# Residual feed-forward layer on condition-mixed tokens, by seven block products

A Trainium2 kernel in raw Bass, and a series of changes to it. Each change is traced through the code, then its result is given.

For each of two passes the kernel mixes the tokens with condition matrices picked by `itok`, then computes two matrix products with a GELU between them and adds the result, with `b2`, to the input held in `acc`. Each matrix product is built from seven block products, and each of its operands is split by the scalar engine (`high1`, `high2`, `y_high`, `y1_high`) and the vector engine (`low1`, `low2`, `y_low`, `y1_low`) into two parts that the tensor engine multiplies in three matmuls. Apart from the `y` tiles, the operands go through rings of three `lhs` and three `rhs` buffers, the sums collect in the eight banks of `ps`, and GpSimd prepares the weight combinations of the first matrix product. The sync queue moves weights, hidden tiles and outputs between DRAM and hand-placed SBUF regions. All ordering between engines comes from explicit semaphores such as `lhs_lo`, `rhs_lo`, `step_done`, `tile_done` and `acc_added`.

## The inputs

The reference program's inputs, by name, type and shape:

~~~text
x: float32 [32, 64, 1024]
itok_B_0_15: int32 [32]
L0_cond_weights: float32 [16, 64, 64]
L0_ffn_inter_w: float32 [1024, 4096]
L0_ffn_inter_b: float32 [4096]
L0_ffn_output_w: float32 [4096, 1024]
L0_ffn_output_b: float32 [1024]
~~~

## The kernel

This version passes the check below.

~~~python
from contextlib import ExitStack
import concourse.bass as bass
from concourse import mybir
F32 = mybir.dt.float32
F32R = mybir.dt.float32r
I32 = mybir.dt.int32
ALU = mybir.AluOpType
ACT = mybir.ActivationFunctionType
P = 128
BANK = 512
KIB = 1024
BASE = 1152
PRODUCTS = 7
FRESH = (0, 1, 5)
ROLE = (0, 1, 0, 1, 0, 1, 0)
def build(nc, x, itok, cond_w, w1, b1, w2, b2, out):
    B, C, D = x.shape
    SETS = cond_w.shape[0]
    F = w1.shape[1]
    PER = P // C
    PASSES = 2
    TILES = B // PER // PASSES
    KB = D // P
    KH = KB // 2
    GROUP = 512
    NG = F // GROUP
    PAIRS = 2 * NG
    CHUNKS = 2 * PRODUCTS
    S1STEPS = NG * CHUNKS
    S2STEPS = PAIRS * PRODUCTS
    STEPS = S1STEPS + S2STEPS
    RING = 3
    LAG = 5
    WARM = 15
    HRING = 4
    TB = 4
    assert (PER, TILES, KB, NG, PASSES) == (2, 8, 8, 8, 2)
    x_tok = x.rearrange("(h j s) c t -> h (s c) j t", h=PASSES, s=PER)
    out_tok = out.rearrange("(h j s) c t -> h (s c) j t", h=PASSES, s=PER)
    cond_sets = cond_w.rearrange("s c d -> c s d")
    w1_v = w1.rearrange("(k p) f -> p k f", p=P)
    w2_v = w2.rearrange("(g k b p) d -> k b p g d", k=2, b=2, p=P)
    h_mem = nc.dram_tensor("h_mem", [PASSES, PRODUCTS, NG, P, 2 * BANK], F32, kind="Internal").ap()
    y_raw_mem = nc.dram_tensor("y_raw_mem", [KH, P, 4, BANK], F32, kind="Internal").ap()
    y_mem = nc.dram_tensor("y_mem", [PRODUCTS, P, 2, KH, BANK], F32, kind="Internal").ap()
    with ExitStack() as ctx:
        def at(name, kib, shape, dt=F32):
            return nc.alloc_sbuf_tensor_at(name, [P, *shape], dt, offset=BASE + int(kib * KIB))
        def sem(name):
            return ctx.enter_context(nc.semaphore(name))
        W11 = at("W11", 0, [PAIRS, BANK])
        W12 = at("W12", 32, [PAIRS, BANK])
        W22 = at("W22", 64, [PAIRS, BANK])
        W21 = at("W21", 96, [PAIRS, BANK])
        y = [at(f"y{i}", 16 * i, [2, KH, BANK], F32R) for i in range(PRODUCTS)]
        y_whole = {i: at(f"y_whole{i}", 16 * i + 8, [KH, BANK]) for i in (2, 3, 4, 5, 6)}
        b11 = t1_y = y_whole[2]
        b22 = y_whole[3]
        b12 = t3_y = y_whole[4]
        b21 = y_whole[5]
        t2_y = t4_y = y_whole[6]
        w1_raw = [at("w1_raw0", 112, [KB, GROUP]), at("w1_raw1", 128, [KB, GROUP])]
        c11, c12, c22, c21 = (at(n, 144 + 4 * i, [2, BANK]) for i, n in enumerate(("c11", "c12", "c22", "c21")))
        acc = at("acc", 128, [TILES, D])
        x1 = [at(f"x1_{j}", k, [D]) for j, k in enumerate((128, 132, 136, 140, 156, 216, 200, 184))]
        lhs = [at(f"lhs{i}", 160 + 4 * i, [2, BANK], F32R) for i in range(RING)]
        rhs = [at(f"rhs{i}", 172 + 4 * i, [2, BANK], F32R) for i in range(RING)]
        s4_w, s1_w, s2_w = (at(n, 172 + 4 * i, [KH, 2 * P]) for i, n in enumerate(("s4_w", "s1_w", "s2_w")))
        x0 = at("x0", 172, [TILES, D])
        y1_stage = [at(f"y1_stage{i}", 188 + 4 * i, [KB, P]) for i in range(2)]
        h_raw = [at(f"h_raw{i}", 184 + 4 * i, [2, BANK]) for i in range(HRING)]
        hs1, hs2, hs3, hs4 = (at(f"hs{i + 1}", 200 + 4 * i, [2, BANK]) for i in range(4))
        y1_in = at("y1_in", 184, [4, BANK])
        y1_out = [at(f"y1_out{i}", 192 + 4 * i, [2, BANK], F32R) for i in range(2)]
        cond_all = at("cond_all", 204, [SETS, C])[0:C]
        wdiag = at("wdiag", 208, [PASSES * TILES, P])
        b2_all = at("b2_all", 216, [D])
        b1_rows = at("b1_rows", 220, [P])
        b1_col = at("b1_col", 220.5, [F // P])
        ident = at("ident", 220.75, [F // P])
        itok_sb = at("itok_sb", 221, [B], I32)
        ones = at("ones", 96, [2 * P])
        table_ahead = at("table_ahead", 221.25, [8])
        ps = ctx.enter_context(nc.psum_tensor("ps", [P, 8, BANK], F32))
        itok_in = sem("itok_in")
        cond_in = sem("cond_in")
        b1_in = sem("b1_in")
        b2_in = sem("b2_in")
        x0_in = [sem(f"x0_in{j}") for j in range(TILES)]
        x0_half = sem("x0_half")
        x1_in = [sem(f"x1_in{j}") for j in range(TILES)]
        x_in = [sem(f"x_in{j}") for j in range(TILES)]
        w1_in = [[sem(f"w1_in{i}{k}") for k in range(2)] for i in range(2)]
        w2_in = {q: [sem(f"w2_in{q}{i}") for i in range(2)] for q in ("11", "12", "22", "21")}
        h_in = [sem(f"h_in{i}") for i in range(HRING)]
        y1_staged = [sem(f"y1_staged{i}") for i in range(2)]
        y1_back = sem("y1_back")
        y1_kept = [sem(f"y1_kept{i}") for i in range(2)]
        y_in = [sem(f"y_in{i}") for i in range(PRODUCTS)]
        c11_kept, c21_kept, c22_kept = sem("c11_kept"), sem("c21_kept"), sem("c22_kept")
        hs_kept = [sem(f"hs_kept{i + 1}") for i in range(4)]
        out_kept = [sem(f"out_kept{i}") for i in range(5)]
        out_done = sem("out_done")
        ones_made = sem("ones_made")
        wdiag_zero = sem("wdiag_zero")
        picked = [sem(f"picked_{e}") for e in ("pool", "act", "dve")]
        picked1 = sem("picked1")
        ident_zero = sem("ident_zero")
        ident_made = sem("ident_made")
        s_made = [sem(f"s_made{i + 1}") for i in range(4)]
        t_made = [sem(f"t_made{i + 1}") for i in range(4)]
        b1_turned = sem("b1_turned")
        cond_done = sem("cond_done")
        cond1_done = sem("cond1_done")
        step_done = sem("step_done")
        tile_done = sem("tile_done")
        kept_act = sem("kept_act")
        y1_taken = sem("y1_taken")
        y_hi = sem("y_hi")
        lhs_hi = sem("lhs_hi")
        rhs_hi = sem("rhs_hi")
        s1_copied = sem("s1_copied")
        p5_copied = sem("p5_copied")
        s2_copied = sem("s2_copied")
        c11_gelu, c12_gelu, c21_gelu, c22_gelu = (sem(f"{n}_gelu") for n in ("c11", "c12", "c21", "c22"))
        y1_hi = sem("y1_hi")
        b1_ready = sem("b1_ready")
        kept_dve = sem("kept_dve")
        y_t = sem("y_t")
        y_split = sem("y_split")
        lhs_lo = sem("lhs_lo")
        rhs_lo = sem("rhs_lo")
        c11_added, c12_added, c22_added = (sem(f"{n}_added") for n in ("c11", "c12", "c22"))
        hs_made = [sem(f"hs_made{i + 1}") for i in range(4)]
        b2_added = sem("b2_added")
        acc_added = sem("acc_added")
        y1_t = sem("y1_t")
        y1_split = sem("y1_split")
        block = ctx.enter_context(nc.Block())
        def blk(b):
            return slice(b * P, (b + 1) * P)
        def step1(h, g, c):
            return h * STEPS + g * CHUNKS + c
        def step2(h, j, q=0):
            return h * STEPS + S1STEPS + j * PAIRS + q
        def rhs_n(h, j, q=0):
            return h * S2STEPS + j * PAIRS + q
        def pair_of(j, q):
            return (q + PAIRS // 2) % PAIRS if j == PRODUCTS - 1 else q
        def bank1(h, g, role, p):
            return 4 * ((g + h) % 2) + 2 * role + p
        def bank2(h, j, tb):
            return 4 * ((ROLE[j] + h) % 2) + tb
        def w1_part(h, g, c):
            i, p = divmod(c, 2)
            raw = w1_raw[g % 2]
            lo, hi = slice(p * P, (p + 1) * P), slice((2 + p) * P, (3 + p) * P)
            return (raw[:, 0:KH, lo], s1_w[:, :, lo], s2_w[:, :, lo], s4_w[:, :, lo],
                    raw[:, 0:KH, hi], raw[:, KH:KB, lo], raw[:, KH:KB, hi])[i]
        def split1(s, part):
            return lhs[s % RING][:, part, :].rearrange("p (k f) -> p k f", k=KH)
        def w2_part(j, q):
            return (W11, W11, W11, W22, W12, W21, W21)[j][:, pair_of(j, q), :]
        def h_part(j, q):
            n = j * NG + q // 2
            return n % HRING, h_raw[n % HRING][:, q % 2, :]
        def y1_item(g, c):
            slot = 6 * (g - 1) + c // 2 - 1
            kb, i = divmod(slot, PRODUCTS + 2)
            return kb * PRODUCTS + i - 2 if 0 < g < NG - 1 and c in range(2, CHUNKS, 2) and i >= 2 else None
        BEHIND = (1, 1, 3, 3, 5, 5, 7, 9)
        def pick(engine, i):
            j, s = divmod(i, PER)
            which = engine.value_load(itok_sb[0:1, i:i + 1], min_val=0, max_val=SETS - 1)
            rows = slice(s * C, (s + 1) * C)
            return wdiag[rows, j:j + 1, rows], cond_all[:, bass.ds(which, 1), :]
        QUARTER = ((0, 0), (1, 1), (0, 1), (0, 1), (1, 1), (0, 0), (1, 0))
        @block.sync
        def _(sp):
            def load_w1(h, g):
                i = g % 2
                n = h * NG + g
                if n >= 2 and g >= 2:
                    sp.wait_ge(lhs_lo, step1(h, g - 2, CHUNKS))
                for k in range(2):
                    sp.dma_start(w1_raw[i][:, k * KH:(k + 1) * KH, :],
                                 w1_v[:, k * KH:(k + 1) * KH, g * GROUP:(g + 1) * GROUP]).then_inc(w1_in[i][k], 16)
            def keep(h, product, g, tile, done):
                sp.dma_start(h_mem[h, product, g], tile[:].rearrange("p b t -> p (b t)")).then_inc(done, 16)
            def keep_rest(h, g):
                n = h * NG + g + 1
                sp.wait_ge(hs_made[0], n)
                keep(h, 1, g, hs1, hs_kept[0])
                sp.wait_ge(c11_gelu, 2 * n)
                keep(h, 0, g, c11, c11_kept)
                if g == NG - 1:
                    load_h(h, HRING)
                if (h, g) == (0, 0):
                    for i in range(2):
                        sp.wait_ge(y1_staged[i], 32 * TB)
                    sp.dma_start(y1_in[:], y_raw_mem[0]).then_inc(y1_back, 16)
                sp.wait_ge(hs_made[2], n)
                keep(h, 4, g, hs3, hs_kept[2])
                sp.wait_ge(c21_gelu, 2 * n)
                keep(h, 5, g, c21, c21_kept)
                if g == NG - 1:
                    load_h(h, HRING + 1)
                sp.wait_ge(hs_made[1], n)
                keep(h, 2, g, hs2, hs_kept[1])
                sp.wait_ge(hs_made[3], n)
                keep(h, 3, g, hs4, hs_kept[3])
            def load_h(h, n):
                j, i = divmod(n, NG)
                g = (i + NG // 2) % NG if j == PRODUCTS - 1 else i
                kept = (c11_kept, hs_kept[0], hs_kept[1], hs_kept[3], hs_kept[2], c21_kept, c22_kept)[j]
                sp.wait_ge(kept, 16 * (h * NG + g + 1))
                if n >= HRING:
                    sp.wait_ge(lhs_lo, step2(h, 0, 2 * (n - HRING) + 2))
                elif h > 0:
                    sp.wait_ge(lhs_lo, step2(h - 1, PRODUCTS))
                else:
                    sp.wait_ge(y1_kept[n % 2], 16 * KH * PRODUCTS // 2)
                sp.dma_start(h_raw[n % HRING][:].rearrange("p b t -> p (b t)"), h_mem[h, j, g]).then_inc(h_in[n % HRING], 16)
            def load_w2(q, half):
                k, n = int(q[0]) - 1, int(q[1]) - 1
                tile = {"11": W11, "12": W12, "22": W22, "21": W21}[q]
                for b in range(2):
                    gs = slice(half * NG // 2, (half + 1) * NG // 2)
                    pairs = slice(half * NG + b, (half + 1) * NG, 2)
                    sp.dma_start(tile[:, pairs, :], w2_v[k, b][:, gs, n * BANK:(n + 1) * BANK]).then_inc(w2_in[q][half], 16)
            def keep_y1(item):
                kb, i = divmod(item, PRODUCTS)
                sp.wait_ge(y1_split, item + 1)
                sp.dma_start(y_mem[i][:, :, kb, :], y1_out[item % 2][:].bitcast(F32)).then_inc(y1_kept[item % 2], 16)
                if i == PRODUCTS - 1 and kb + 1 < KH:
                    sp.dma_start(y1_in[:], y_raw_mem[kb + 1]).then_inc(y1_back, 16)
            def load_x(h, j):
                sp.dma_start(acc[:, j, :], x_tok[h, :, j, :]).then_inc(x_in[j], 16)
            def store(h, j, done):
                m, n = QUARTER[j]
                cols = slice(n * BANK, (n + 1) * BANK)
                sp.dma_start(out_tok[h, :, 4 * m:4 * m + 4, cols], acc[:, 4 * m:4 * m + 4, cols]).then_inc(done, 16)
            def load_y(i):
                sp.dma_start(y[i][:].bitcast(F32), y_mem[i]).then_inc(y_in[i], 16)
            sp.dma_start(cond_all[:, 0:SETS // 2], cond_sets[:, 0:SETS // 2]).then_inc(cond_in, 16)
            sp.dma_start(x0[:, 0, 0:BANK], x_tok[0, :, 0, 0:BANK]).then_inc(x0_half, 16)
            sp.dma_start(x0[:, 0, BANK:D], x_tok[0, :, 0, BANK:D]).then_inc(x0_in[0], 16)
            for j in range(1, TILES):
                sp.dma_start(x0[:, j, :], x_tok[0, :, j, :]).then_inc(x0_in[j], 16)
            load_w1(0, 0)
            for j in range(TILES):
                if j == TILES - 2:
                    sp.wait_ge(cond_done, 2 * KB)
                sp.dma_start(x1[j][:], x_tok[1, :, j, :]).then_inc(x1_in[j], 16)
            for j in range(TILES):
                sp.wait_ge(y1_taken, 2 * (j + 1))
                n, cols = j // TB, blk(j % TB)
                for k in range(2):
                    sp.dma_start(y_raw_mem[:, :, 2 * k + n, cols].rearrange("k p t -> p k t"),
                                 y1_stage[j % 2][:, k * KH:(k + 1) * KH, :]).then_inc(y1_staged[j % 2], 16)
                if j == TB:
                    load_w1(0, 1)
            for h in range(PASSES):
                for g in range(NG):
                    if g + 1 < NG and (h, g) != (0, 0):
                        if (h, g) == (1, 0):
                            sp.wait_ge(out_kept[0], 16)
                            sp.wait_ge(out_kept[1], 16)
                        load_w1(h, g + 1)
                    if g > 0:
                        keep_rest(h, g - 1)
                    if (h, g) == (0, 2):
                        sp.dma_start(b2_all[:], b2.partition_broadcast(P)).then_inc(b2_in, 16)
                    if h == 0:
                        for c in range(CHUNKS):
                            if y1_item(g, c) is not None:
                                keep_y1(y1_item(g, c))
                    if g == NG - 1:
                        for n in range(HRING):
                            load_h(h, n)
                        sp.wait_ge(step_done, step1(h, g, 4))
                        for half in range(2):
                            load_w2("11", half)
                        sp.wait_ge(step_done, step1(h, g, 8))
                        for half in range(2):
                            load_w2("12", half)
                    sp.wait_ge(c22_gelu, 2 * (h * NG + g + 1))
                    keep(h, 6, g, c22, c22_kept)
                keep_rest(h, NG - 1)
                for n in range(HRING + 2, PRODUCTS * NG):
                    load_h(h, n)
                    if n == 6:
                        sp.wait_ge(lhs_lo, step1(h, NG - 1, CHUNKS))
                        for j in range(TB):
                            load_x(h, j)
                    if n == 7:
                        sp.wait_ge(c11_kept, 16 * (h + 1) * NG)
                        sp.wait_ge(c21_kept, 16 * (h + 1) * NG)
                        sp.wait_ge(c22_kept, 16 * (h + 1) * NG)
                        sp.wait_ge(hs_made[3], (h + 1) * NG)
                        for j in range(TB, TILES):
                            load_x(h, j)
                    if n == 8:
                        sp.wait_ge(step_done, step1(h, NG - 1, 12))
                        for half in range(2):
                            load_w2("22", half)
                    if n == 12:
                        sp.wait_ge(step_done, step1(h, NG - 1, CHUNKS))
                        for half in range(2):
                            load_w2("21", half)
                    if h == 0:
                        if n == 44:
                            sp.wait_ge(t_made[2], PAIRS)
                            sp.wait_ge(rhs_lo, rhs_n(h, 4))
                            load_y(4)
                            load_y(5)
                        if n == 46:
                            sp.wait_ge(rhs_lo, rhs_n(h, 5))
                            load_y(2)
                            load_y(3)
                        if n == 52:
                            sp.wait_ge(t_made[3], PAIRS)
                            load_y(0)
                            load_y(1)
                    if n == 45:
                        sp.wait_ge(b2_added, (h + 1) * TILES)
                        sp.wait_ge(acc_added, (h * PRODUCTS + 4) * 2)
                        store(h, 3, out_kept[0] if h == 0 else out_done)
                    if n == 47:
                        sp.wait_ge(acc_added, (h * PRODUCTS + 5) * 2)
                        store(h, 4, out_kept[2] if h == 0 else out_done)
                    if n == 54:
                        sp.wait_ge(acc_added, (h * PRODUCTS + 6) * 2)
                        store(h, 5, out_kept[1] if h == 0 else out_done)
                if h == 0:
                    sp.wait_ge(rhs_lo, rhs_n(h, 6, PAIRS // 2))
                    load_w1(1, 0)
                    m, n = QUARTER[6]
                    cols = slice(n * BANK, (n + 1) * BANK)
                    for u in range(2):
                        sp.wait_ge(acc_added, PRODUCTS * 2 - 1 + u)
                        rows = slice(4 * m + 2 * u, 4 * m + 2 * u + 2)
                        sp.dma_start(out_tok[0, :, rows, cols], acc[:, rows, cols]).then_inc(out_kept[3 + u], 16)
                    load_y(6)
            m, n = QUARTER[6]
            for tb in range(TB):
                sp.wait_ge(acc_added, (2 * PRODUCTS - 1) * 2 + tb + 1)
                cols = slice(n * BANK, (n + 1) * BANK)
                sp.dma_start(out_tok[1, :, 4 * m + tb, cols], acc[:, 4 * m + tb, cols]).then_inc(out_done, 16)
            for i in range(5):
                sp.wait_ge(out_kept[i], 16)
            sp.wait_ge(out_done, 16 * (3 + TB))
        @block.gpsimd
        def _(pool):
            pool.dma_start(itok_sb[0:1], itok.rearrange("(o b) -> o b", o=1)).then_inc(itok_in, 16)
            nc.gpsimd.memset(wdiag[0:C, :, C:P], 0.0).then_inc(wdiag_zero, 1)
            nc.gpsimd.memset(wdiag[C:P, :, 0:C], 0.0).then_inc(wdiag_zero, 1)
            nc.gpsimd.memset(ident[0:F // P], 0.0).then_inc(ident_zero, 1)
            pool.wait_ge(ident_zero, 1)
            nc.gpsimd.affine_select(out=ident[0:F // P], in_=ident[0:F // P], compare_op=ALU.not_equal, fill=1.0, base=0,
                                    pattern=[[-1, F // P]], channel_multiplier=1).then_inc(ident_made, 1)
            pool.wait_ge(itok_in, 16)
            pool.wait_ge(cond_in, 32)
            for i in range(0, TILES * PER, 3):
                to, of = pick(pool, i)
                nc.gpsimd.tensor_copy(to, of).then_inc(picked[0], 1)
            pool.wait_ge(picked[0], 6)
            def picks1(first_j, end_j):
                for i in range((TILES + first_j) * PER, (TILES + end_j) * PER):
                    to, of = pick(pool, i)
                    nc.gpsimd.tensor_copy(to, of).then_inc(picked1, 1)
                pool.wait_ge(picked1, end_j * PER)
            picks1(0, TILES)
            for h in range(PASSES):
                for g in range(NG):
                    n = h * NG + g
                    raw = w1_raw[g % 2]
                    a11, a12 = raw[:, 0:KH, 0:2 * P], raw[:, KH:KB, 0:2 * P]
                    a21, a22 = raw[:, 0:KH, 2 * P:4 * P], raw[:, KH:KB, 2 * P:4 * P]
                    for k in range(2):
                        pool.wait_ge(w1_in[g % 2][k], 16 * (n // 2 + 1))
                    if g > 0:
                        pool.wait_ge(lhs_lo, step1(h, g - 1, 4))
                    elif h > 0:
                        pool.wait_ge(step_done, step2(h - 1, PRODUCTS, -2))
                    else:
                        pool.wait_ge(cond_done, KB)
                        pool.wait_ge(lhs_lo, 2)
                    nc.gpsimd.tensor_tensor(s1_w[:], a21, a22, ALU.add).then_inc(s_made[0], 1)
                    if g > 0:
                        pool.wait_ge(lhs_lo, step1(h, g - 1, 6))
                    elif h > 0:
                        pool.wait_ge(step_done, step2(h - 1, PRODUCTS, -1))
                    else:
                        pool.wait_ge(lhs_lo, 4)
                    pool.wait_ge(s_made[0], n + 1)
                    nc.gpsimd.tensor_tensor(s2_w[:], s1_w[:], a11, ALU.subtract).then_inc(s_made[1], 1)
                    if g > 0:
                        pool.wait_ge(lhs_lo, step1(h, g - 1, 8))
                    elif h > 0:
                        pool.wait_ge(step_done, step2(h - 1, PRODUCTS))
                    else:
                        pool.wait_ge(lhs_lo, 6)
                    pool.wait_ge(s_made[1], n + 1)
                    nc.gpsimd.tensor_tensor(s4_w[:], a12, s2_w[:], ALU.subtract).then_inc(s_made[3], 1)
                    nc.gpsimd.tensor_tensor(a21, a11, a21, ALU.subtract).then_inc(s_made[2], 1)
        @block.tensor
        def _(pe):
            def cond(n):
                for j in range(n * TB, (n + 1) * TB):
                    pe.wait_ge(x0_in[j] if j else x0_half, 16)
                    for e in range(3):
                        pe.wait_ge(picked[e], len(range(e, PER * (j + 1), 3)))
                    for kb in range(KB):
                        if j == 0 and kb == KH:
                            pe.wait_ge(x0_in[0], 16)
                        if j == TB:
                            pe.wait_ge(kept_dve if kb % 2 else kept_act, kb // 2 + 1)
                        last = nc.tensor.matmul(ps[:, kb, blk(j - n * TB)], x0[:, j, blk(kb)], wdiag[:, j, :],
                                                start=True, stop=True)
                        if j == n * TB + TB - 1:
                            last.then_inc(cond_done, 1)
            def cond1(j):
                pe.wait_ge(x1_in[j], 16)
                pe.wait_ge(picked1, PER * (j + 1))
                if j == 1:
                    pe.wait_ge(b1_ready, 1)
                if j < 2:
                    pe.wait_ge(kept_act, KB)
                    pe.wait_ge(kept_dve, KB)
                else:
                    pe.wait_ge(y1_taken, 2 * (j - 1))
                for kb in range(KB):
                    last = nc.tensor.matmul(ps[:, 4 + 2 * (j % 2) + kb // KH, blk(kb % KH)], x1[j][:, blk(kb)],
                                            wdiag[:, TILES + j, :], start=True, stop=True)
                    if kb % KH == KH - 1:
                        last.then_inc(cond1_done, 1)
            def turn_b1():
                pe.wait_ge(b1_in, 16)
                pe.wait_ge(ident_made, 1)
                pe.wait_ge(kept_dve, KB)
                nc.tensor.matmul(ps[:, 7, 0:F // P], b1_rows[0:F // P], ident[0:F // P],
                                 start=True, stop=True).then_inc(b1_turned, 1)
            def first(h, g, c):
                i, p = divmod(c, 2)
                s, n = step1(h, g, c), h * NG + g
                bank = bank1(h, g, ROLE[i], p)
                if i == 0 and g >= 2:
                    pe.wait_ge(c21_gelu, 2 * (n - 2) + p + 1)
                elif i == 0 and h > 0:
                    pe.wait_ge(acc_added, (PRODUCTS if g else PRODUCTS - 1) * 2)
                elif i == 0 and g == 0:
                    pe.wait_ge(kept_dve if p else kept_act, KH + 1)
                elif i == 0:
                    pe.wait_ge(y1_taken, 2 * TILES)
                if i == 1 and h == 0 and g == 0:
                    pe.wait_ge(kept_dve if p else kept_act, KH + 2)
                if i == 1 and g >= 2:
                    pe.wait_ge(c11_added, 2 * (n - 2) + p + 1)
                if i == 2:
                    pe.wait_ge(s1_copied, 2 * n + p + 1)
                if i == 3:
                    pe.wait_ge(p5_copied, 2 * n + p + 1)
                if i == 4:
                    pe.wait_ge(s2_copied, 2 * n + p + 1)
                if i == 5:
                    pe.wait_ge(c12_added, 2 * n + p + 1)
                if i == 6:
                    pe.wait_ge(c22_added, 2 * n + p + 1)
                if g == 0 and p == 0:
                    if h > 0:
                        pe.wait_ge(y_in[i], 16)
                pe.wait_ge(lhs_lo, s + 1)
                hi, lo = split1(s, 0), split1(s, 1)
                for k in range(KH):
                    if (h, g, p) == (0, 0, 0) and k % 2 == 0:
                        pe.wait_ge(y_split, 2 * i + k // 2 + 1)
                    for u, (w, part) in enumerate(((hi, 0), (hi, 1), (lo, 0))):
                        last = nc.tensor.matmul(ps[:, bank, :], w[:, k, :], y[i][:, part, k, :],
                                                start=(i in FRESH and k == 0 and u == 0),
                                                stop=(k == KH - 1 and u == 2), skip_group_check=True)
                last.then_inc(step_done, 1)
            def second(h, j, q):
                s, r = step2(h, j, q), (j * PAIRS + q) % RING
                pe.wait_ge(lhs_lo, s + 1)
                pe.wait_ge(rhs_lo, rhs_n(h, j, q) + 1)
                for tb in range(TB):
                    if q == 0 and j >= 2 and tb % 2 == 0:
                        pe.wait_ge(acc_added, (h * PRODUCTS + j - 2) * 2 + tb // 2 + 1)
                    if q == 0 and j < 2 and tb == 0:
                        pe.wait_ge(c21_gelu, 2 * (h * NG + NG - 1 + j))
                        pe.wait_ge(c11_added, 2 * (h * NG + NG - 1 + j))
                    width = BANK if (h, j) != (PASSES - 1, PRODUCTS - 1) else BANK // 2 if q < PAIRS // 2 else BANK // 4
                    for u, (a, w) in enumerate(((0, 0), (0, 1), (1, 0))):
                        for n in range(0, BANK, width):
                            cols = slice(n, n + width)
                            last = nc.tensor.matmul(ps[:, bank2(h, j, tb), cols], lhs[s % RING][:, a, blk(tb)], rhs[r][:, w, cols],
                                                    start=(j in FRESH and q == 0 and u == 0),
                                                    stop=(q == PAIRS - 1 and u == 2), skip_group_check=True)
                    if step2(h, j, q) == PASSES * STEPS - 1:
                        last.then_inc(tile_done, 1)
                if step2(h, j, q) < PASSES * STEPS - 1:
                    last.then_inc(step_done, 1)
            pe.wait_ge(ones_made, 1)
            for i in range(WARM):
                nc.tensor.matmul(ps[:, i % 2, 0:P], ones[:, 0:P], ones[:, P:2 * P], start=True, stop=True)
            pe.wait_ge(wdiag_zero, 2)
            for n in range(2):
                cond(n)
            for h in range(PASSES):
                for g in range(NG):
                    for c in range(CHUNKS):
                        first(h, g, c)
                        if (h, g, c) == (0, 0, 0):
                            turn_b1()
                        if (h, g) == (0, 0):
                            for j in range(TILES):
                                if BEHIND[j] == c:
                                    cond1(j)
                for j in range(PRODUCTS):
                    for q in range(PAIRS):
                        second(h, j, q)
        @block.scalar
        def _(act):
            def y_keep(n):
                for kb in range(0, KB, 2):
                    act.wait_ge(cond_done, n * KB + kb + 1)
                    to = ((b11, b12), (b21, b22))[kb // KH][n]
                    nc.scalar.activation(to[:, kb % KH, :], ps[:, kb, :], ACT.Copy).then_inc(kept_act, 1)
            def y1_take(j):
                for k in range(2):
                    act.wait_ge(cond1_done, 2 * j + k + 1)
                    if j >= 2 and k == 0:
                        act.wait_ge(y1_staged[j % 2], 32 * (j // 2))
                    nc.scalar.activation(y1_stage[j % 2][:, k * KH:(k + 1) * KH, :].rearrange("p k t -> p (k t)"),
                                         ps[:, 4 + 2 * (j % 2) + k, :], ACT.Copy).then_inc(y1_taken, 1)
            def y_high(i):
                for u in range(2):
                    if i in (0, 3, 5):
                        act.wait_ge(kept_act, {0: u + 1, 3: KB, 5: KB}[i])
                        act.wait_ge(kept_dve, {0: u + 1, 3: KB, 5: KB}[i])
                    else:
                        act.wait_ge(y_t, 2 * (0, 1, 2, 0, 3, 0, 4)[i] + u - 1)
                    whole = (b11, t1_y, t2_y, b22, t3_y, b21, t4_y)[i]
                    half = slice(2 * u, 2 * u + 2)
                    nc.scalar.activation(y[i][:, 0, half, :], whole[:, half, :], ACT.Copy).then_inc(y_hi, 1)
            def high1(h, g, c):
                i, p = divmod(c, 2)
                s, n = step1(h, g, c), h * NG + g
                if s >= RING:
                    act.wait_ge(step_done, s - RING + 1)
                if i in (0, 5, 6):
                    act.wait_ge(w1_in[g % 2][i != 0], 16 * (n // 2 + 1))
                else:
                    act.wait_ge(s_made[(None, 0, 1, 3, 2)[i]], n + 1)
                nc.scalar.activation(split1(s, 0), w1_part(h, g, c), ACT.Copy).then_inc(lhs_hi, 1)
            def copy1(h, g, c, p, to, copied):
                act.wait_ge(step_done, step1(h, g, c) + 1)
                role = ROLE[c // 2]
                nc.scalar.activation(to[:, p, :], ps[:, bank1(h, g, role, p), :], ACT.Copy).then_inc(copied, 1)
            def gelu(g, m, p, tile, of, made):
                nc.scalar.activation(tile[:, p, :], of, ACT.Gelu_apprx_tanh,
                                     bias=b1_col[:, 4 * g + 2 * m + p:4 * g + 2 * m + p + 1]).then_inc(made, 1)
            def gelu_c11(h, g, p):
                act.wait_ge(c11_added, 2 * (h * NG + g) + p + 1)
                gelu(g, 0, p, c11, c11[:, p, :], c11_gelu)
            def gelu_c21(h, g, p):
                n = h * NG + g
                act.wait_ge(step_done, step1(h, g, 12 + p) + 1)
                if g > 0 and p == 0:
                    act.wait_ge(c21_kept, 16 * n)
                    act.wait_ge(hs_made[3], n)
                gelu(g, 1, p, c21, ps[:, bank1(h, g, 0, p), :], c21_gelu)
            def trail(h, g, c):
                if c == 0:
                    gelu_c11(h, g, 0)
                if c == 1:
                    gelu_c11(h, g, 1)
                    gelu_c21(h, g, 0)
                if c == 2:
                    gelu_c21(h, g, 1)
            def within(h, g, c):
                n = h * NG + g
                if c in (4, 5):
                    p = c - 4
                    if g > 0 and p == 0:
                        act.wait_ge(c11_kept, 16 * n)
                        act.wait_ge(hs_made[1], n)
                    if (h, g, p) == (1, 0, 0):
                        act.wait_ge(out_kept[2], 16)
                        act.wait_ge(out_kept[3], 16)
                    copy1(h, g, p, p, c11, s1_copied)
                if c in (6, 7):
                    p = c - 6
                    if g > 0 and p == 0:
                        act.wait_ge(c22_kept, 16 * n)
                    if (h, g, p) == (1, 0, 0):
                        act.wait_ge(out_kept[4], 16)
                    copy1(h, g, 2 + p, p, c22, p5_copied)
                if c in (8, 9):
                    copy1(h, g, c - 4, c - 8, c12, s2_copied)
                if c in (10, 11):
                    p = c - 10
                    act.wait_ge(c12_added, 2 * n + p + 1)
                    gelu(g, 0, p, c12, c12[:, p, :], c12_gelu)
                if c in (12, 13):
                    p = c - 12
                    act.wait_ge(c22_added, 2 * n + p + 1)
                    gelu(g, 1, p, c22, c22[:, p, :], c22_gelu)
            def high2(h, j, q):
                s, r = step2(h, j, q), (j * PAIRS + q) % RING
                pair = pair_of(j, q)
                half = pair * 2 // PAIRS
                slot, of = h_part(j, q)
                act.wait_ge(step_done, s - RING + 1)
                act.wait_ge(h_in[slot], 16 * ((h * PRODUCTS * NG + j * NG + q // 2) // HRING + 1))
                nc.scalar.activation(lhs[s % RING][:, 0, :], of, ACT.Copy).then_inc(lhs_hi, 1)
                if j == 0:
                    act.wait_ge(w2_in["11"][half], 32 * (h + 1))
                elif j == 3:
                    act.wait_ge(w2_in["22"][half], 32 * (h + 1))
                elif j == 5:
                    act.wait_ge(w2_in["21"][half], 32 * (h + 1))
                else:
                    act.wait_ge(t_made[{1: 0, 2: 1, 4: 2, 6: 3}[j]], h * PAIRS + pair + 1)
                nc.scalar.activation(rhs[r][:, 0, :], w2_part(j, q), ACT.Copy).then_inc(rhs_hi, 1)
            def y1_high(kb, i):
                item = kb * PRODUCTS + i
                if i == 0:
                    act.wait_ge(y1_back, 16 * (kb + 1))
                if i in (1, 2, 4, 6):
                    act.wait_ge(y1_t, 4 * kb + {1: 1, 2: 2, 4: 3, 6: 4}[i])
                if item >= 2:
                    act.wait_ge(y1_kept[item % 2], 16 * (item // 2))
                nc.scalar.activation(y1_out[item % 2][:, 0, :], y1_in[:, (0, 0, 0, 3, 1, 2, 2)[i], :], ACT.Copy).then_inc(y1_hi, 1)
            act.dma_start(cond_all[:, SETS // 2:SETS], cond_sets[:, SETS // 2:SETS]).then_inc(cond_in, 16)
            act.dma_start(b1_rows[0:F // P], b1.rearrange("(a p) -> a p", p=P)).then_inc(b1_in, 16)
            act.wait_ge(ident_made, 1)
            nc.scalar.activation(table_ahead[0:F // P, 0:1], ident[0:F // P, 0:1], ACT.Gelu_apprx_tanh)
            act.wait_ge(itok_in, 16)
            act.wait_ge(cond_in, 32)
            for i in range(1, TILES * PER, 3):
                to, of = pick(act, i)
                nc.scalar.activation(to, of, ACT.Copy).then_inc(picked[1], 1)
            y_keep(0)
            y_high(0)
            high1(0, 0, 0)
            high1(0, 0, 1)
            y_keep(1)
            y_high(1)
            for h in range(PASSES):
                for g in range(NG):
                    for c in range(CHUNKS):
                        if (h, g) != (0, 0) or c >= 2:
                            high1(h, g, c)
                        if (h, g) == (0, 0) and c in (3, 5, 7, 8, 10):
                            y_high({3: 2, 5: 3, 7: 4, 8: 5, 10: 6}[c])
                        if (h, g) == (0, 0):
                            for j in range(TILES):
                                if BEHIND[j] + 3 == c:
                                    y1_take(j)
                        if g > 0:
                            trail(h, g - 1, c)
                        within(h, g, c)
                        if h == 0 and y1_item(g, c) is not None:
                            y1_high(*divmod(y1_item(g, c), PRODUCTS))
                for j in range(PRODUCTS):
                    for q in range(PAIRS):
                        high2(h, j, q)
                        if j == 0:
                            trail(h, NG - 1, q)
        @block.vector
        def _(dve):
            def y_keep(n):
                for kb in range(1, KB, 2):
                    dve.wait_ge(cond_done, n * KB + kb + 1)
                    to = ((b11, b12), (b21, b22))[kb // KH][n]
                    nc.vector.tensor_copy(to[:, kb % KH, :], ps[:, kb, :]).then_inc(kept_dve, 1)
            def y_low(i):
                whole = (b11, t1_y, t2_y, b22, t3_y, b21, t4_y)[i]
                for u in range(2):
                    dve.wait_ge(y_hi, 2 * i + u + 1)
                    half = slice(2 * u, 2 * u + 2)
                    nc.vector.tensor_tensor(y[i][:, 1, half, :], whole[:, half, :], y[i][:, 0, half, :].bitcast(F32),
                                            ALU.subtract).then_inc(y_split, 1)
            def y_sum(to, a, b):
                for u in range(2):
                    half = slice(2 * u, 2 * u + 2)
                    nc.vector.tensor_tensor(to[:, half], a[:, half], b[:, half], ALU.subtract).then_inc(y_t, 1)
            def low1(h, g, c):
                s = step1(h, g, c)
                dve.wait_ge(lhs_hi, s + 1)
                nc.vector.tensor_tensor(split1(s, 1), w1_part(h, g, c), split1(s, 0).bitcast(F32),
                                        ALU.subtract).then_inc(lhs_lo, 1)
            def add1(h, g, c, p, tile, added):
                dve.wait_ge(step_done, step1(h, g, c) + 1)
                bank = bank1(h, g, ROLE[c // 2], p)
                nc.vector.tensor_tensor(tile[:, p, :], ps[:, bank, :], tile[:, p, :], ALU.add).then_inc(added, 1)
            def add_c11(h, g, p):
                dve.wait_ge(s1_copied, 2 * (h * NG + g) + p + 1)
                add1(h, g, 10 + p, p, c11, c11_added)
            def combine(to, a, b, op, made):
                nc.vector.tensor_tensor(to[:], a[:], b[:], op).then_inc(made, 1)
            def trail(h, g, c):
                n = h * NG + g + 1
                if c == 0:
                    add_c11(h, g, 1)
                    dve.wait_ge(c12_gelu, 2 * n)
                    dve.wait_ge(c22_gelu, 2 * n)
                    if n > 1:
                        dve.wait_ge(hs_kept[0], 16 * (n - 1))
                    combine(hs1, c12, c22, ALU.add, hs_made[0])
                if c == 2:
                    dve.wait_ge(c11_gelu, 2 * n)
                    if n > 1:
                        dve.wait_ge(hs_kept[2], 16 * (n - 1))
                    combine(hs3, c11, c12, ALU.subtract, hs_made[2])
                if c == 3:
                    dve.wait_ge(hs_made[0], n)
                    if n > 1:
                        dve.wait_ge(hs_kept[1], 16 * (n - 1))
                    combine(hs2, hs1, c11, ALU.subtract, hs_made[1])
                if c == 4:
                    dve.wait_ge(c21_gelu, 2 * n)
                    dve.wait_ge(hs_made[1], n)
                    if n > 1:
                        dve.wait_ge(hs_kept[3], 16 * (n - 1))
                    combine(hs4, c21, hs2, ALU.subtract, hs_made[3])
            def within(h, g, c):
                n = h * NG + g
                if c in (9, 10):
                    p = c - 9
                    dve.wait_ge(s2_copied, 2 * n + p + 1)
                    add1(h, g, 6 + p, p, c12, c12_added)
                if c in (11, 12):
                    p = c - 11
                    dve.wait_ge(p5_copied, 2 * n + p + 1)
                    add1(h, g, 8 + p, p, c22, c22_added)
                if c == 13:
                    add_c11(h, g, 0)
            def low2(h, j, q):
                s, r = step2(h, j, q), (j * PAIRS + q) % RING
                slot, of = h_part(j, q)
                dve.wait_ge(lhs_hi, s + 1)
                nc.vector.tensor_tensor(lhs[s % RING][:, 1, :], of, lhs[s % RING][:, 0, :].bitcast(F32),
                                        ALU.subtract).then_inc(lhs_lo, 1)
                dve.wait_ge(rhs_hi, rhs_n(h, j, q) + 1)
                nc.vector.tensor_tensor(rhs[r][:, 1, :], w2_part(j, q), rhs[r][:, 0, :].bitcast(F32),
                                        ALU.subtract).then_inc(rhs_lo, 1)
            def add2(h, j, u, tiles):
                m, n = QUARTER[j]
                if step2(h, j, PAIRS) == PASSES * STEPS:
                    dve.wait_ge(tile_done, (u + 1) * tiles)
                else:
                    dve.wait_ge(step_done, step2(h, j, PAIRS))
                if j < 2 and u == 0:
                    for i in range(TILES):
                        dve.wait_ge(x_in[i], 16 * (h + 1))
                rows = slice(4 * m + u * tiles, 4 * m + (u + 1) * tiles)
                banks = slice(bank2(h, j, u * tiles), bank2(h, j, u * tiles) + tiles)
                cols = slice(n * BANK, (n + 1) * BANK)
                nc.vector.tensor_tensor(acc[:, rows, cols], ps[:, banks, :], acc[:, rows, cols],
                                        ALU.add).then_inc(acc_added, 1)
            def add_b2(h, j):
                nc.vector.tensor_tensor(acc[:, j, :], acc[:, j, :], b2_all[:], ALU.add).then_inc(b2_added, 1)
            def combine_w2(h, n, pair):
                if n == 0:
                    dve.wait_ge(w2_in["12"][pair * 2 // PAIRS], 32 * (h + 1))
                if n == 1:
                    dve.wait_ge(w2_in["22"][pair * 2 // PAIRS], 32 * (h + 1))
                to, a, b = ((W11, W12, W11), (W11, W22, W11), (W12, W22, W12), (W21, W21, W11))[n]
                nc.vector.tensor_tensor(to[:, pair], a[:, pair], b[:, pair], ALU.subtract).then_inc(t_made[n], 1)
            def y1_sum(kb, n):
                to, a, b = ((0, 1, 0), (0, 3, 0), (1, 3, 1), (2, 2, 0))[n]
                if n == 0:
                    dve.wait_ge(y1_back, 16 * (kb + 1))
                if n in (1, 3):
                    dve.wait_ge(y1_t, 4 * kb + (1 if n == 1 else 3))
                nc.vector.tensor_tensor(y1_in[:, to, :], y1_in[:, a, :], y1_in[:, b, :], ALU.subtract).then_inc(y1_t, 1)
            def y1_low(kb, i):
                item = kb * PRODUCTS + i
                dve.wait_ge(y1_hi, item + 1)
                o = y1_out[item % 2]
                nc.vector.tensor_tensor(o[:, 1, :], y1_in[:, (0, 0, 0, 3, 1, 2, 2)[i], :], o[:, 0, :].bitcast(F32),
                                        ALU.subtract).then_inc(y1_split, 1)
            nc.vector.memset(ones[:], 1.0).then_inc(ones_made, 1)
            dve.wait_ge(itok_in, 16)
            dve.wait_ge(cond_in, 32)
            for i in range(2, TILES * PER, 3):
                to, of = pick(dve, i)
                nc.vector.tensor_copy(to, of).then_inc(picked[2], 1)
            y_keep(0)
            y_low(0)
            low1(0, 0, 0)
            low1(0, 0, 1)
            y_keep(1)
            dve.wait_ge(kept_act, KB)
            dve.wait_ge(kept_dve, KB)
            y_sum(t1_y, b12, b11)
            dve.wait_ge(b1_turned, 1)
            nc.vector.tensor_copy(b1_col[:], ps[:, 7, 0:F // P]).then_inc(b1_ready, 1)
            y_low(1)
            for h in range(PASSES):
                for g in range(NG):
                    for c in range(CHUNKS):
                        if (h, g) != (0, 0) or c >= 2:
                            low1(h, g, c)
                        if (h, g) == (0, 0):
                            if c == 3:
                                y_sum(t2_y, b22, t1_y)
                                y_low(2)
                            if c == 5:
                                y_sum(t3_y, b22, b12)
                                y_low(3)
                            if c == 7:
                                y_low(4)
                                y_sum(t4_y, b21, t2_y)
                            if c in (9, 11):
                                y_low({9: 5, 11: 6}[c])
                        if g > 0:
                            trail(h, g - 1, c)
                        if (h, g) == (1, 0) and c == 1:
                            add2(0, 6, 0, 2)
                            add2(0, 6, 1, 2)
                        within(h, g, c)
                        if h == 0 and y1_item(g, c + 1) is not None:
                            kb, i = divmod(y1_item(g, c + 1), PRODUCTS)
                            if i in (1, 2, 4, 6):
                                y1_sum(kb, {1: 0, 2: 1, 4: 2, 6: 3}[i])
                        if h == 0 and y1_item(g, c) is not None:
                            y1_low(*divmod(y1_item(g, c), PRODUCTS))
                for j in range(PRODUCTS):
                    for q in range(PAIRS):
                        low2(h, j, q)
                        if j == 0:
                            trail(h, NG - 1, q)
                        done = j * PAIRS + q - LAG
                        if 0 <= done < 3 * PAIRS:
                            combine_w2(h, done // PAIRS, done % PAIRS)
                        if 0 <= done + LAG - 2 - 5 * PAIRS < PAIRS:
                            combine_w2(h, 3, done + LAG - 2 - 5 * PAIRS)
                        if j > 0 and q in (2, 3):
                            add2(h, j - 1, q - 2, 2)
                        if j == 3 and q >= 8:
                            if q == 8:
                                dve.wait_ge(b2_in, 16)
                            add_b2(h, q - 8)
            for tb in range(TB):
                add2(1, 6, tb, 1)
_INS = ["x", "itok_B_0_15", "L0_cond_weights", "L0_ffn_inter_w", "L0_ffn_inter_b", "L0_ffn_output_w", "L0_ffn_output_b"]
def kernel(**inputs):
    import numpy as _np
    import concourse.bacc as _bacc
    from concourse import mybir as _mybir
    from concourse.bass_utils import run_bass_kernel_spmd as _run
    nc = _bacc.Bacc("TRN2", target_bir_lowering=False, num_devices=1, dynamic_dma_scratch_size=1024)
    arrays, args = {}, []
    for name in _INS:
        a = _np.ascontiguousarray(inputs[name])
        arrays[f"in_{name}_dram"] = a
        args.append(nc.dram_tensor(f"in_{name}_dram", a.shape, _mybir.dt.from_np(a.dtype), kind="ExternalInput").ap())
    out = nc.dram_tensor("out_dram", arrays["in_x_dram"].shape, F32, kind="ExternalOutput").ap()
    build(nc, *args, out)
    r = _run(nc, [arrays], core_ids=[0])
    return r.results[0]["out_dram"]
~~~

## The check

Each version is built for the chip and then run in the instruction-level simulator with its race detector on. The run must end, and the outputs must be finite and agree with the reference within bounds. A version can fail by a data race (a PSUM bank conflict among them), a semaphore race, a deadlock, NaN or inf, wrong values, a read of memory that it has not written, or a refusal by the build. The simulator fills memory that was never written with NaN and refuses most reads of bytes that still belong to an earlier tile.

## Change 1, to the kernel above

~~~diff
--- before.py
+++ after.py
@@ -490,17 +490,30 @@
                     if q == 0 and j < 2 and tb == 0:
                         pe.wait_ge(c21_gelu, 2 * (h * NG + NG - 1 + j))
                         pe.wait_ge(c11_added, 2 * (h * NG + NG - 1 + j))
-                    width = BANK if (h, j) != (PASSES - 1, PRODUCTS - 1) else BANK // 2 if q < PAIRS // 2 else BANK // 4
                     for u, (a, w) in enumerate(((0, 0), (0, 1), (1, 0))):
-                        for n in range(0, BANK, width):
-                            cols = slice(n, n + width)
-                            last = nc.tensor.matmul(ps[:, bank2(h, j, tb), cols], lhs[s % RING][:, a, blk(tb)], rhs[r][:, w, cols],
-                                                    start=(j in FRESH and q == 0 and u == 0),
-                                                    stop=(q == PAIRS - 1 and u == 2), skip_group_check=True)
+                        last = nc.tensor.matmul(ps[:, bank2(h, j, tb), :], lhs[s % RING][:, a, blk(tb)], rhs[r][:, w, :],
+                                                start=(j in FRESH and q == 0 and u == 0),
+                                                stop=(q == PAIRS - 1 and u == 2), skip_group_check=True)
                     if step2(h, j, q) == PASSES * STEPS - 1:
                         last.then_inc(tile_done, 1)
                 if step2(h, j, q) < PASSES * STEPS - 1:
                     last.then_inc(step_done, 1)
+            def second_by_rows(h, j, q):
+                s, r = step2(h, j, q), (j * PAIRS + q) % RING
+                assert j not in FRESH and j >= 2
+                pe.wait_ge(lhs_lo, s + 1)
+                pe.wait_ge(rhs_lo, rhs_n(h, j, q) + 1)
+                if q == 0:
+                    pe.wait_ge(acc_added, (h * PRODUCTS + j - 1) * 2)
+                for tb in range(TB):
+                    for u, (a, w) in enumerate(((0, 0), (0, 1), (1, 0))):
+                        for half in range(2):
+                            rows = slice(half * P // 2, (half + 1) * P // 2)
+                            of = (tb + half * TB // 2) % TB
+                            last = nc.tensor.matmul(ps[:, bank2(h, j, of), :], lhs[s % RING][rows, a, blk(of)], rhs[r][rows, w, :],
+                                                    start=False, stop=(q == PAIRS - 1 and u == 2 and half != (of < TB // 2)),
+                                                    skip_group_check=True)
+                last.then_inc(step_done, 1)
             pe.wait_ge(ones_made, 1)
             for i in range(WARM):
                 nc.tensor.matmul(ps[:, i % 2, 0:P], ones[:, 0:P], ones[:, P:2 * P], start=True, stop=True)
@@ -519,7 +532,10 @@
                                     cond1(j)
                 for j in range(PRODUCTS):
                     for q in range(PAIRS):
-                        second(h, j, q)
+                        if (h, j) == (1, 3):
+                            second_by_rows(h, j, q)
+                        else:
+                            second(h, j, q)
         @block.scalar
         def _(act):
             def y_keep(n):
~~~

In the second pass, product 3 goes through a new `second_by_rows`, which splits each contraction into two 64-row halves aimed at different banks, and `second` loses its narrower column widths. Two things are to be checked: whether matmuls of different row halves never write one bank of `ps` at the same time, and whether `step_done`, raised once per step, covers every read of `lhs` and `rhs`.

For `(h, j) == (1, 3)`, `bank2(h, j, of)` equals `of`, so a step writes banks 0 to 3. Rows 0-63 write bank `tb`; rows 64-127 write bank `(tb + half * TB // 2) % TB`. The pairs are banks 0 and 2 at `tb` 0, 1 and 3 at `tb` 1, 2 and 0 at `tb` 2. Bank 2 therefore gets the last lower-half matmul of `tb` 0, then six matmuls elsewhere, then the first upper-half matmul of `tb` 2.

The waits on `lhs_lo`, `rhs_lo` and `acc_added` all stand before the `tb` loop, and none of the first 23 matmuls raises a semaphore. The Trainium skill's PSUM page says that different row tiles cannot access one bank at the same time and that software must synchronize them. Nothing here does.

`last.then_inc(step_done, 1)` sits on the 24th matmul. Matmuls complete in program order, so the count covers every read of `lhs[s % RING]` and `rhs[r]`, and that place holds. The two writes to bank 2 at `q` 0 stay unordered.

Verdict: it fails with a data race.

Result: the version failed with a data race.

~~~text
PsumBankConflict: PSUM bank conflict (core 0): PE WRITE(ps) and the earlier PE WRITE(ps) both use PSUM bank 2, partitions 0-31, and nothing orders them: the earlier instruction is PE instruction #4758 and engine PE is only synchronized with PE instructions through #4728. PSUM collision: two Tensor Engine matmuls from different row tiles (stationary operands at SBUF partitions 64 and 0, tiling mode 64x128) write the same PSUM bank quadrant (partitions 0-127 and 0-127) without ordering. The PE array runs different row tiles of one tiling mode concurrently; on trn2 this is NRT error 1004 (PSUM_COLLISION) at 4 or more fp32 columns per matmul and silently wrong sums at 1-2 columns. Order the two with a semaphore wait, or put them on different banks. (neuron-cc's scheduler fences such pairs, in a pass concourse does not run; Tile serializes the accesses to each PSUM bank.)
[cut]
~~~

## Change 2, to the kernel above

~~~diff
--- before.py
+++ after.py
@@ -635,8 +635,8 @@
                 nc.scalar.activation(y1_out[item % 2][:, 0, :], y1_in[:, (0, 0, 0, 3, 1, 2, 2)[i], :], ACT.Copy).then_inc(y1_hi, 1)
             act.dma_start(cond_all[:, SETS // 2:SETS], cond_sets[:, SETS // 2:SETS]).then_inc(cond_in, 16)
             act.dma_start(b1_rows[0:F // P], b1.rearrange("(a p) -> a p", p=P)).then_inc(b1_in, 16)
-            act.wait_ge(ident_made, 1)
-            nc.scalar.activation(table_ahead[0:F // P, 0:1], ident[0:F // P, 0:1], ACT.Gelu_apprx_tanh)
+            act.wait_ge(ones_made, 1)
+            nc.scalar.activation(table_ahead[:, 0:1], ones[:, 0:1], ACT.Gelu_apprx_tanh)
             act.wait_ge(itok_in, 16)
             act.wait_ge(cond_in, 32)
             for i in range(1, TILES * PER, 3):
@@ -653,6 +653,9 @@
                     for c in range(CHUNKS):
                         if (h, g) != (0, 0) or c >= 2:
                             high1(h, g, c)
+                        if (h, g, c) == (0, 0, 3):
+                            y1_take(0)
+                            y1_take(1)
                         if (h, g) == (0, 0) and c in (3, 5, 7, 8, 10):
                             y_high({3: 2, 5: 3, 7: 4, 8: 5, 10: 6}[c])
                         if (h, g) == (0, 0):
~~~

The early Gelu into `table_ahead` now reads `ones` after `ones_made`, and calls of `y1_take(0)` and `y1_take(1)` are added at step 3 of the first group. Two things are to be checked: whether `ones` holds its written values when the scalar engine reads it, and whether each `y1_taken` count that `cond1`, `first` and the sync queue wait for means the tiles they name were copied.

`ones` is written by the vector engine's first instruction, which raises `ones_made` to 1, and `act.wait_ge(ones_made, 1)` precedes the Gelu. Its bytes, 96 to 97 KiB, next belong to `y[6]`, which the scalar engine itself fills at step 10 in `y_high(6)`. The early read is sound.

`BEHIND[j] + 3` is 4 for `j` 0 and 1, so the loop below still calls `y1_take(0)` and `y1_take(1)` at step 4. The added calls at step 3 raise `y1_taken` to 4. At 2 the sync queue starts its DMAs from `y1_stage[0]` into `y_raw_mem`; their completion raises `y1_staged[0]`.

At step 4 the second `y1_take(0)` writes `y1_stage[0]` again. Its guard `if j >= 2 and k == 0:` skips the wait on `y1_staged`, and `cond1_done` is long satisfied. The write can land while the DMA still reads the buffer.

The counts are wrong too: 6 now means tile 0 copied twice, yet `cond1(4)` takes it for tile 2. The overwrite comes first, because `y1_taken` passes 4 only through that write.

Verdict: it fails with a data race.

Result: the version failed with a data race.

~~~text
RaceCondition: Single-core race (core 0)
WRITE(y1_stage0_90) without proper synchronization with prior op READ(y1_stage0_90) that updates y1_staged0 to 16, but this WRITE only waited on y1_staged0 >= 0. The prior op is SDMA packets on HWDGE queue of SP (qSPDynamicHW) engines 0,1,2,3,4,5,6,7,8,9,10,11,12,13,14,15 (#20 on engine 0).
Prior Instruction I-137 :  SP DMACopy wait:S[y1_taken]>=2 out=[dt.float32@y_raw_mem_set:[[2048, 128], [262144, 4], [1, 128]]] in=[dt.float32@y1_stage0_90_set:[[1024, 128], [128, 4], [1, 128]]] queue=qSPDynamicHW mode=Copy oob_is_err=True cce_op=AluOpType.bypass single_packet=False ant_dge_precooked=True  update:S[y1_staged0]+=16
[cut]
~~~

## Change 3, to the kernel above

~~~diff
--- before.py
+++ after.py
@@ -174,6 +174,7 @@
             which = engine.value_load(itok_sb[0:1, i:i + 1], min_val=0, max_val=SETS - 1)
             rows = slice(s * C, (s + 1) * C)
             return wdiag[rows, j:j + 1, rows], cond_all[:, bass.ds(which, 1), :]
+        PARTS = (slice(0, BANK // 2), slice(BANK // 2, BANK))
         QUARTER = ((0, 0), (1, 1), (0, 1), (0, 1), (1, 1), (0, 0), (1, 0))
         @block.sync
         def _(sp):
@@ -343,13 +344,17 @@
                         sp.dma_start(out_tok[0, :, rows, cols], acc[:, rows, cols]).then_inc(out_kept[3 + u], 16)
                     load_y(6)
             m, n = QUARTER[6]
-            for tb in range(TB):
+            for tb in range(TB - 1):
                 sp.wait_ge(acc_added, (2 * PRODUCTS - 1) * 2 + tb + 1)
                 cols = slice(n * BANK, (n + 1) * BANK)
                 sp.dma_start(out_tok[1, :, 4 * m + tb, cols], acc[:, 4 * m + tb, cols]).then_inc(out_done, 16)
+            for u, part in enumerate(PARTS):
+                sp.wait_ge(acc_added, (2 * PRODUCTS - 1) * 2 + TB + u)
+                cols = slice(n * BANK + part.start, n * BANK + part.stop)
+                sp.dma_start(out_tok[1, :, 4 * m + TB - 1, cols], acc[:, 4 * m + TB - 1, cols]).then_inc(out_done, 16)
             for i in range(5):
                 sp.wait_ge(out_kept[i], 16)
-            sp.wait_ge(out_done, 16 * (3 + TB))
+            sp.wait_ge(out_done, 16 * (3 + TB - 1 + len(PARTS)))
         @block.gpsimd
         def _(pool):
             pool.dma_start(itok_sb[0:1], itok.rearrange("(o b) -> o b", o=1)).then_inc(itok_in, 16)
@@ -490,15 +495,15 @@
                     if q == 0 and j < 2 and tb == 0:
                         pe.wait_ge(c21_gelu, 2 * (h * NG + NG - 1 + j))
                         pe.wait_ge(c11_added, 2 * (h * NG + NG - 1 + j))
-                    width = BANK if (h, j) != (PASSES - 1, PRODUCTS - 1) else BANK // 2 if q < PAIRS // 2 else BANK // 4
-                    for u, (a, w) in enumerate(((0, 0), (0, 1), (1, 0))):
-                        for n in range(0, BANK, width):
-                            cols = slice(n, n + width)
-                            last = nc.tensor.matmul(ps[:, bank2(h, j, tb), cols], lhs[s % RING][:, a, blk(tb)], rhs[r][:, w, cols],
+                    ends = step2(h, j, q) == PASSES * STEPS - 1
+                    for cols in PARTS if ends and tb == TB - 1 else (slice(0, BANK),):
+                        for u, (a, w) in enumerate(((0, 0), (0, 1), (1, 0))):
+                            last = nc.tensor.matmul(ps[:, bank2(h, j, tb), cols], lhs[s % RING][:, a, blk(tb)],
+                                                    rhs[r][:, w, cols],
                                                     start=(j in FRESH and q == 0 and u == 0),
                                                     stop=(q == PAIRS - 1 and u == 2), skip_group_check=True)
-                    if step2(h, j, q) == PASSES * STEPS - 1:
-                        last.then_inc(tile_done, 1)
+                        if ends:
+                            last.then_inc(tile_done, 1)
                 if step2(h, j, q) < PASSES * STEPS - 1:
                     last.then_inc(step_done, 1)
             pe.wait_ge(ones_made, 1)
@@ -845,8 +850,14 @@
                             if q == 8:
                                 dve.wait_ge(b2_in, 16)
                             add_b2(h, q - 8)
-            for tb in range(TB):
+            for tb in range(TB - 1):
                 add2(1, 6, tb, 1)
+            m, n = QUARTER[6]
+            for u, part in enumerate(PARTS):
+                dve.wait_ge(tile_done, TB + u)
+                cols = slice(n * BANK + part.start, n * BANK + part.stop)
+                tile = acc[:, 4 * m + TB - 1, cols]
+                nc.vector.tensor_tensor(tile, ps[:, bank2(1, 6, TB - 1), part], tile, ALU.add).then_inc(acc_added, 1)
 _INS = ["x", "itok_B_0_15", "L0_cond_weights", "L0_ffn_inter_w", "L0_ffn_inter_b", "L0_ffn_output_w", "L0_ffn_output_b"]
 def kernel(**inputs):
     import numpy as _np
~~~

The last tile's final step, addition and store are split into two column halves given by `PARTS`, and the narrower matmuls elsewhere in the last product become full-width. Two things are to be checked: whether each `tile_done` and `acc_added` count names the piece its waiter uses, and whether the vector engine's read of the first half stays clear of matmuls writing the same bank of `ps`.

In the last step, tiles 0 to 2 raise `tile_done` once each and tile 3 once per part, so counts 4 and 5 name its two halves, matching `dve.wait_ge(tile_done, TB + u)`. `acc_added` stands at 26 before tile 0 and ends at 31; the stores of the halves wait for 30 and 31. `out_done` gathers three quarter stores, three tiles and two halves, 8 times 16, as the final wait asks. Each count names its piece.

For the last tile `bank2(1, 6, TB - 1)` is 7. The loop over `cols` finishes columns 0-255 first, and that third matmul raises `tile_done` to 4. Three more matmuls then write columns 256-511 of bank 7 on all 128 partitions.

On count 4 the vector engine starts its addition, reading columns 0-255 of bank 7 on the same partitions. Only count 5 covers the later three matmuls, and the first half does not wait for it. The Trainium skill's PSUM page says that two engines on one bank and quadrant collide even at disjoint columns, so this read and those writes conflict.

Verdict: it fails with a data race.

Result: the version failed with a data race.

~~~text
PsumBankConflict: PSUM bank conflict (core 0): DVE READ(ps) and the earlier PE WRITE(ps) both use PSUM bank 7, partitions 0-31, and nothing orders them: the earlier instruction is PE instruction #5523 and engine DVE is only synchronized with PE instructions through #5520. Two engines may not access one 2048-byte PSUM bank within the same 32-partition quadrant at the same time, reads included and whether or not their bytes overlap (here partitions 0-127 on PE and 0-127 on DVE): the bank is one single-ported RAM per partition and the hardware does not arbitrate. On trn2 the NEFF runs to completion and NRT reports TRAINIUM_NC_ERROR_TYPE_PSUM_COLLISION (NRT_EXEC_COMPLETED_WITH_ERR, code 1004), a colliding read can return corrupted data and a colliding Activation or DVE write is mostly dropped; measured for every pairing of a PE write, an Activation read or write and a DVE read or write in one block, clean across quadrants and across banks. Order the two with a semaphore wait, or put them on different banks. (neuron-cc's scheduler fences such pairs, in a pass concourse does not run; Tile serializes the accesses to each PSUM bank.)
[cut]
~~~

## Change 4, to the kernel above

~~~diff
--- before.py
+++ after.py
@@ -114,6 +114,7 @@
         cond1_done = sem("cond1_done")
         step_done = sem("step_done")
         tile_done = sem("tile_done")
+        upper_done, lower_done = sem("upper_done"), sem("lower_done")
         kept_act = sem("kept_act")
         y1_taken = sem("y1_taken")
         y_hi = sem("y_hi")
@@ -490,17 +491,41 @@
                     if q == 0 and j < 2 and tb == 0:
                         pe.wait_ge(c21_gelu, 2 * (h * NG + NG - 1 + j))
                         pe.wait_ge(c11_added, 2 * (h * NG + NG - 1 + j))
-                    width = BANK if (h, j) != (PASSES - 1, PRODUCTS - 1) else BANK // 2 if q < PAIRS // 2 else BANK // 4
                     for u, (a, w) in enumerate(((0, 0), (0, 1), (1, 0))):
-                        for n in range(0, BANK, width):
-                            cols = slice(n, n + width)
-                            last = nc.tensor.matmul(ps[:, bank2(h, j, tb), cols], lhs[s % RING][:, a, blk(tb)], rhs[r][:, w, cols],
-                                                    start=(j in FRESH and q == 0 and u == 0),
-                                                    stop=(q == PAIRS - 1 and u == 2), skip_group_check=True)
+                        last = nc.tensor.matmul(ps[:, bank2(h, j, tb), :], lhs[s % RING][:, a, blk(tb)], rhs[r][:, w, :],
+                                                start=(j in FRESH and q == 0 and u == 0),
+                                                stop=(q == PAIRS - 1 and u == 2), skip_group_check=True)
                     if step2(h, j, q) == PASSES * STEPS - 1:
                         last.then_inc(tile_done, 1)
                 if step2(h, j, q) < PASSES * STEPS - 1:
                     last.then_inc(step_done, 1)
+            def second_by_rows(h, j, q):
+                s, r = step2(h, j, q), (j * PAIRS + q) % RING
+                assert j not in FRESH and j >= 2
+                pe.wait_ge(lhs_lo, s + 1)
+                pe.wait_ge(rhs_lo, rhs_n(h, j, q) + 1)
+                if q == 0:
+                    pe.wait_ge(acc_added, (h * PRODUCTS + j - 1) * 2)
+                for tb in range(TB):
+                    n = q * TB + tb
+                    if n >= 2:
+                        pe.wait_ge(upper_done, n - 1)
+                    if tb >= 2:
+                        pe.wait_ge(lower_done, q * (TB - 1) + tb - 1)
+                    elif tb == 1 and q > 0:
+                        pe.wait_ge(step_done, s)
+                    elif q > 0:
+                        pe.wait_ge(lower_done, q * (TB - 1))
+                    for u, (a, w) in enumerate(((0, 0), (0, 1), (1, 0))):
+                        for half, of in ((0, tb), (1, (tb + TB // 2) % TB)):
+                            rows = slice(half * P // 2, (half + 1) * P // 2)
+                            last = nc.tensor.matmul(ps[:, bank2(h, j, of), :], lhs[s % RING][rows, a, blk(of)], rhs[r][rows, w, :],
+                                                    start=False, stop=(q == PAIRS - 1 and u == 2),
+                                                    skip_group_check=True)
+                            if u == 2 and half == 0:
+                                last.then_inc(upper_done, 1)
+                            elif u == 2:
+                                last.then_inc(lower_done if tb < TB - 1 else step_done, 1)
             pe.wait_ge(ones_made, 1)
             for i in range(WARM):
                 nc.tensor.matmul(ps[:, i % 2, 0:P], ones[:, 0:P], ones[:, P:2 * P], start=True, stop=True)
@@ -519,7 +544,10 @@
                                     cond1(j)
                 for j in range(PRODUCTS):
                     for q in range(PAIRS):
-                        second(h, j, q)
+                        if (h, j) == (1, 3):
+                            second_by_rows(h, j, q)
+                        else:
+                            second(h, j, q)
         @block.scalar
         def _(act):
             def y_keep(n):
~~~

In the second pass, product 3 goes through a new `second_by_rows`, which interleaves two 64-row halves under `upper_done`, `lower_done` and `step_done`, and `second` loses its narrower column widths. Two things are to be checked: whether those waits keep different row halves from writing one bank of `ps` at once, and whether each `step_done` count means all of that step's matmuls have finished.

At trip `n = q * TB + tb`, rows 0-63 write bank `tb` and rows 64-127 bank `(tb + 2) % 4`. Trips `n - 1` and `n` give the two halves four different banks; the halves first meet on a bank two trips apart, and the counts waited for also cover every earlier trip. `upper_done` gains 1 per trip, so `n - 1` means the upper half of trip `n - 2` ended. `lower_done` gains 3 per step: `q * (TB - 1) + tb - 1` names the lower half of `tb - 2`, and at `tb` 0 `q * (TB - 1)` names the previous step's `tb` 2. At `tb` 1 `step_done` at `s` names its `tb` 3. Every such pair is ordered, by increments on matmuls already issued, so no wait starves.

`step_done` is raised by the lower half at `tb` 3, `u` 2, the 24th and last matmul of the step. The Trainium skill's TensorE page states that matmuls complete in program order, concurrent tiles included, so the count covers all 24. `high2` may refill `lhs` and `rhs`, and `add2` may read banks 0 to 3. In `second`, one 512-column matmul still fills one bank and `tile_done` still rises once per tile.

Verdict: it passes the check.

Result: the version passed the check.
